# A change to a kernel

A Trainium2 kernel in raw Bass. Each change is traced through the code before it is run; then its result is given, and at the end why.

## The inputs

From the reference program:

~~~python
kernel_name = 'mk_sandwich_d4_jaxref_r4_51ba25'
~~~

The reference program's inputs, by name, type and shape:

~~~text
L0_attn_x: float32 [4, 1024, 256]
L0_attn_w_q: float32 [256, 256]
L0_attn_w_k: float32 [256, 256]
L0_attn_w_v: float32 [256, 256]
L0_attn_w_o: float32 [256, 256]
L0_ffn_W: float32 [256, 256]
L0_ffn_b: float32 [256]
L0_ffn_lora_down: float32 [4, 100]
L0_ffn_lora_up: float32 [50, 4]
L0_ffn_down_aux: float32 [100, 256]
L0_ffn_up_aux: float32 [256, 50]
L1_attn_Wq: float32 [256, 256]
L1_attn_bq: float32 [256]
L1_attn_Wk: float32 [256, 32]
L1_attn_bk: float32 [32]
L1_attn_Wv: float32 [256, 32]
L1_attn_bv: float32 [32]
L1_attn_Wo: float32 [256, 256]
L1_attn_bo: float32 [256]
L1_ffn_gate_w: float32 [256, 16]
L1_ffn_gate_b: float32 [16]
L1_ffn_shared_wg: float32 [256, 128]
L1_ffn_shared_wu: float32 [256, 128]
L1_ffn_shared_wd: float32 [128, 256]
L1_ffn_experts_wg: float32 [16, 256, 128]
L1_ffn_experts_wu: float32 [16, 256, 128]
L1_ffn_experts_wd: float32 [16, 128, 256]
L2_attn_in_proj_w: float32 [1024, 256]
L2_attn_conv_w: float32 [512, 1, 4]
L2_attn_conv_b: float32 [512]
L2_attn_x_proj_w: float32 [96, 512]
L2_attn_dt_proj_w: float32 [512, 64]
L2_attn_dt_proj_b: float32 [512]
L2_attn_A_log: float32 [512, 16]
L2_attn_D: float32 [512]
L2_attn_out_proj_w: float32 [256, 512]
L2_ffn_w1_w: float32 [1024, 256]
L2_ffn_w1_s: float32 [1024]
L2_ffn_w2_w: float32 [1024, 256]
L2_ffn_w2_s: float32 [1024]
L2_ffn_h1_w: float32 [1024, 1024]
L2_ffn_h1_s: float32 [1024]
L2_ffn_h2_w: float32 [1024, 1024]
L2_ffn_h2_s: float32 [1024]
L2_ffn_w3_w: float32 [256, 1024]
L2_ffn_w3_s: float32 [256]
L3_attn_Wq: float32 [256, 256]
L3_attn_Wk: float32 [256, 256]
L3_attn_Wv: float32 [256, 256]
L3_attn_Wo: float32 [256, 256]
L3_attn_rel_emb: float32 [32, 16]
L3_ffn_W1: float32 [1024, 256]
L3_ffn_b1: float32 [1024]
L3_ffn_W2: float32 [256, 1024]
L3_ffn_b2: float32 [256]
~~~

## The kernel

This version passes the check below. Parts that the changes do not touch are left out, as marked.

~~~python
from contextlib import ExitStack
import numpy as np
import concourse.bass as bass
from concourse import mybir
F32 = mybir.dt.float32
BF16 = mybir.dt.bfloat16
I32 = mybir.dt.int32
U32 = mybir.dt.uint32
ALU = mybir.AluOpType
ACT = mybir.ActivationFunctionType
AX = mybir.AxisListType.X
P = 128
BATCH, SEQ, D = 4, 1024, 256
TOKENS = BATCH * SEQ
TILES = TOKENS // P
KC = D // P
BT = 4
TB = BT * P
NB = TILES // BT
SEQ_TILES = SEQ // P
HEADS, HD = 16, 16
SPLIT = 6
STACK = SPLIT * HD
LN_EPS = 1e-5
def wait(eng, sem, value):
    if not isinstance(value, int) or value > 0:
        eng.wait_ge(sem, value)
# ... lines 28 to 39 left out
        self.ident = ctx.enter_context(nc.sbuf_tensor("ident", [P, P], F32))
        self.identb = ctx.enter_context(nc.sbuf_tensor("identb", [P, P], BF16))
# ... lines 42 to 44 left out
        self.psum = ctx.enter_context(nc.psum_tensor("banks", [P, 8, 512], F32))
class Scope:
    def __init__(self, nc, ctx, name):
        self.nc, self.ctx, self.name, self.sems = nc, ctx, name, []
        ctx.callback(self.release)
    def sb(self, name, shape, dt=F32):
        return self.ctx.enter_context(self.nc.sbuf_tensor(f"{self.name}_{name}", shape, dt))
    def sem(self, name):
        self.sems.append(self.nc.alloc_semaphore(f"{self.name}_{name}"))
        return self.sems[-1]
    def release(self):
        for sem in self.sems:
# ... lines 57 to 60 left out
        self.chip, self.nc = chip, chip.nc
# ... lines 62 to 87 left out
    def __init__(self, chip, s, source=None):
        self.chip, self.nc, self.source = chip, chip.nc, source
        self.rows = s.sb("pre_rows", [P, BT, D])
# ... lines 91 to 93 left out
        self.turned = s.sem("turned")
# ... lines 95 to 121 left out
    def __init__(self, chip, s, bank, source=None):
        self.chip, self.nc = chip, chip.nc
# ... lines 124 to 126 left out
        self.rows = s.sb("post_rows", [P, BT, D])
# ... lines 128 to 142 left out
        loaded, cleared = s.sem("loaded"), s.sem("cleared")
        block = ctx.enter_context(nc.Block())
        @block.sync
        def _(sp):
            sp.dma_start(chip.x[:], x_in.rearrange("(t p) d -> p t d", p=P)).then_inc(loaded, 16)
            sp.wait_ge(loaded, 16)
        @block.gpsimd
        def _(g):
            for t, fill in ((chip.ident, 0.0), (chip.identb, 0.0), (chip.ones, 1.0),
                            (chip.eps, LN_EPS), (chip.mhalf, -0.5)):
                nc.gpsimd.memset(t[:], fill)
            g.drain()
            for t in (chip.ident, chip.identb):
                nc.gpsimd.affine_select(out=t[:], in_=t[:], compare_op=ALU.not_equal, fill=1.0,
                                        base=0, pattern=[[-1, P]], channel_multiplier=1)
# ... lines 158 to 161 left out
        stored = s.sem("stored")
        block = ctx.enter_context(nc.Block())
        @block.sync
        def _(sp):
            sp.dma_start(x_out.rearrange("(t p) d -> p t d", p=P), chip.x[:]).then_inc(stored, 16)
            sp.wait_ge(stored, 16)
def projection(chip, name, weight, bias=None, source=None, lora=None):
# ... lines 169 to 174 left out
        loaded, weight_ready = s.sem("loaded"), s.sem("weight_ready")
# ... lines 176 to 185 left out
        block = ctx.enter_context(nc.Block())
        @block.sync
        def _(sp):
            sp.dma_start(w[:], weight.rearrange("(c p) n -> p c n", p=P)).then_inc(loaded, 16)
            if bias is not None:
                sp.dma_start(b[:], bias).then_inc(loaded, 16)
            if lora:
                for t, a in ((ld, down_t), (la, down_aux), (lu, up_t), (lx, up_aux_t)):
                    sp.dma_start(t[:], a).then_inc(loaded, 16)
# ... lines 195 to 234 left out
            def step(n, parity):
                if not (isinstance(n, int) and n == NB - 1):
                    pre.vector(v, n + 1)
                wait(v, projected, n + 1)
                post.vector(v, n)
            paired(v, NB, step)
        @block.gpsimd
        def _(g):
            pre.gpsimd(g, 0)
            def step(n, parity):
                if not (isinstance(n, int) and n == NB - 1):
                    pre.gpsimd(g, n + 1)
                post.gpsimd(g, n)
            paired(g, NB, step)
        @block.scalar
        def _(act):
            pre.scalar(act, 0, 0, projected, 0)
            pre.scalar(act, 1, 1, projected, 0)
            def step(n, parity):
                if not (isinstance(n, int) and n >= NB - 2):
                    pre.scalar(act, n + 2, parity, projected, n + 1)
            paired(act, NB, step)
class Parts:
# ... lines 258 to 260 left out
        self.parts = s.sb(name + "_parts", [P, 3, width], BF16)
    def vector(self, v, value, p=P):
        nc, rest, parts = self.nc, self.rest, self.parts
# ... lines 264 to 270 left out
def attention_inputs(chip, name, wq, wk, wv, scratch, v_sb, rope=None, scale=1.0):
    nc = chip.nc
    with ExitStack() as ctx:
# ... lines 274 to 277 left out
        loaded = s.sem("loaded")
# ... lines 279 to 282 left out
        stored = [s.sem("q_stored"), s.sem("k_stored")]
# ... lines 284 to 289 left out
        block = ctx.enter_context(nc.Block())
        @block.sync
        def _(sp):
# ... lines 293 to 297 left out
            def step(n, parity):
                for j in range(2):
                    wait(sp, cut[j], n + 1)
                    for part in range(3):
                        rows = scratch[j, part, :, bass.ds(n * TB, TB)]
                        for c in range(KC):
                            to = rows.rearrange("(h c e) t -> c h e t", c=KC, e=HD // KC)[c] if rope else \
                                rows[c * P:(c + 1) * P, :]
                            sp.dma_start(to, qk[j].parts[:, part, c * TB:(c + 1) * TB]).then_inc(stored[j], 16)
            paired(sp, NB, step)
            for j in range(2):
                sp.wait_ge(stored[j], 96 * NB)
# ... lines 310 to 333 left out
        def _(act):
            pre.scalar(act, 0, 0, v_done, 0)
            pre.scalar(act, 1, 1, v_done, 0)
            def step(n, parity):
                wait(act, v_done, n + 1)
                nc.scalar.copy(v_sb[:, bass.ds(n * BT, BT), :, 0:HD],
                               v_bank.rearrange("p k (h d) -> p k h d", d=HD)).then_inc(v_used, 1)
                if not (isinstance(n, int) and n >= NB - 2):
                    pre.scalar(act, n + 2, parity, v_done, n + 1)
            paired(act, NB, step)
        @block.gpsimd
        def _(g):
            nc.gpsimd.memset(v_sb[:, :, :, HD:HD + 1], 1.0)
            pre.gpsimd(g, 0)
            def step(n, parity):
                if not (isinstance(n, int) and n == NB - 1):
                    pre.gpsimd(g, n + 1)
            paired(g, NB, step)
        @block.vector
        def _(v):
# ... lines 354 to 356 left out
            def step(n, parity):
                if not (isinstance(n, int) and n == NB - 1):
                    pre.vector(v, n + 1)
                for j, done in ((0, q_done), (1, k_done)):
                    wait(v, done, n + 1)
                    if rope:
                        cs, sn = (t[:, parity * TB:(parity + 1) * TB] for t in (cos, sin))
                        re, im = banks[j][:, 0, :], banks[j][:, 1, :]
                        for o, (x1, y1, x2, y2, op) in enumerate(((re, cs, im, sn, ALU.subtract),
                                                                  (re, sn, im, cs, ALU.add))):
                            nc.vector.tensor_tensor(a[:], x1, y1, ALU.mult)
                            last = nc.vector.tensor_tensor(b[:], x2, y2, ALU.mult)
# ... lines 369 to 373 left out
                    else:
                        nc.vector.tensor_scalar(turned_qk[:], banks[j], scale if j == 0 else 1.0, None,
                                                ALU.mult).then_inc(used[j], 1)
                        v.drain()
                    wait(v, stored[j], n * 96)
                    qk[j].vector(v, turned_qk[:].rearrange("p c t -> p (c t)")).then_inc(cut[j], 1)
            paired(v, NB, step)
def attention_core(chip, name, scratch, v_sb, y, scale, bias=None):
    nc = chip.nc
# ... lines 383 to 417 stand in the diff
            base = (j * 3 + first) * part + batch * SEQ
            return bass.AP(tensor=scratch.tensor, offset=base + head * HD * TOKENS,
                           ap=[[stride * part, count], [TOKENS, HD], [1, SEQ]])
        @block.sync
        def _(sp):
# ... lines 423 to 429 stand in the diff
                    for g in groups:
                        sp.dma_start(stack[row:row + g[2] * HD, :], source(j, g, head, b))\
                            .then_inc(stacked[b], 16)
                        row += g[2] * HD
            def load_band(head):
                parity, at = head % 2, head * 2 * SEQ
                if not isinstance(head, int):
                    parity, at, loaded = bass.ds(sp.snap(parity), 1), sp.snap(at), sp.snap(32 * head)
                    sp.wait_ge(band_ready, loaded)
                    sp.wait_ge(band_used, loaded)
# ... lines 440 to 452 stand in the diff
                load(1, b)
            with sp.Fori(2, HEADS) as head:
                if bias:
# ... lines 456 to 632 stand in the diff
        s = Scope(nc, ctx, name)
        emb, hot = s.sb("emb", [buckets, HEADS]), s.sb("hot", [buckets, 4 * SEQ])
        vals = s.sb("vals", [HEADS, 4 * SEQ])
        loaded, made, copied, stored = s.sem("loaded"), s.sem("made"), s.sem("copied"), s.sem("stored")
        block = ctx.enter_context(nc.Block())
        @block.sync
# ... lines 639 to 649 stand in the diff
            for i in range(8):
                last = nc.tensor.matmul(chip.psum[0:HEADS, i, :], emb[:], hot[:, i * 512:(i + 1) * 512],
                                        start=True, stop=True)
            last.then_inc(made, 1)
        @block.vector
# ... lines 655 to 670 stand in the diff
    HT = hidden // P
    ROUND = 1.5 * 2 ** 23
    with ExitStack() as ctx:
        s = Scope(nc, ctx, name)
        wa, wb = s.sb("wa", [P, KC, hidden]), s.sb("wb", [P, HT, D])
        bias1, bias2 = s.sb("bias1", [P, HT]), s.sb("bias2", [1, D])
# ... lines 677 to 680 left out
        loaded, summed, totals, ternary = s.sem("loaded"), s.sem("summed"), s.sem("totals"), s.sem("ternary")
        hid_ready, hid_used, projected = s.sem("hid_ready"), s.sem("hid_used"), s.sem("projected")
        block = ctx.enter_context(nc.Block())
        @block.sync
        def _(sp):
            sp.dma_start(wa[:], w1.rearrange("(c p) n -> p c n", p=P)).then_inc(loaded, 16)
            sp.dma_start(wb[:], w2.rearrange("(c p) n -> p c n", p=P)).then_inc(loaded, 16)
            sp.dma_start(bias1[:], b1).then_inc(loaded, 16)
            sp.dma_start(bias2[:], b2).then_inc(loaded, 16)
# ... lines 690 to 716 left out
        def _(v):
            v.wait_ge(loaded, 64)
            for i, w in enumerate((wa, wb)):
                last = nc.vector.tensor_reduce(out=sums[:, i:i + 1], in_=w[:].rearrange("p a b -> p (a b)"),
                                               axis=AX, op=ALU.add, apply_absolute_value=True)
# ... lines 722 to 727 left out
            for i, w in enumerate((wa, wb)):
                flat = w[:].rearrange("p a b -> p (a b)")
# ... lines 730 to 740 left out
            def step(n, parity):
                if not (isinstance(n, int) and n == NB - 1):
                    pre.vector(v, n + 1)
                wait(v, projected, n + 1)
                post.vector(v, n)
            paired(v, NB, step)
        @block.gpsimd
        def _(g):
            pre.gpsimd(g, 0)
            def step(n, parity):
                if not (isinstance(n, int) and n == NB - 1):
                    pre.gpsimd(g, n + 1)
                post.gpsimd(g, n)
            paired(g, NB, step)
        @block.scalar
        def _(act):
            act.wait_ge(loaded, 64)
            pre.scalar(act, 0, 0, projected, 0)
            def step(n, parity):
                if not (isinstance(n, int) and n == NB - 1):
                    pre.scalar(act, n + 1, 1 - parity, hid_ready, n * HT)
                wait(act, projected, n)
                for j in range(HT):
                    wait(act, hid_ready, n * HT + j + 1)
                    nc.scalar.activation(h[:, j, :], chip.psum[:, 4 + j % 4, :], ACT.Gelu,
                                         bias=bias1[:, j:j + 1]).then_inc(hid_used, 1)
            paired(act, NB, step)
def gated_mlp(chip, name, w1, w2, h1, h2, w3, scales, s3):
# ... lines 769 to 771 left out
    with ExitStack() as ctx:
# ... lines 773 to 783 left out
        loaded, loaded_h = s.sem("loaded"), s.sem("loaded_h")
# ... lines 785 to 787 left out
        block = ctx.enter_context(nc.Block())
        @block.sync
        def _(sp):
            for t, a in ((wa, w1), (wb, w2)):
                sp.dma_start(t[:], a.rearrange("(c p) n -> p c n", p=P)).then_inc(loaded, 16)
            sp.dma_start(sc[:], scales).then_inc(loaded, 16)
            sp.dma_start(so[:], bass.AP(tensor=s3.tensor, offset=0, ap=[[0, P], [1, D]])).then_inc(loaded, 16)
            for t, a in ((wh[0], h1), (wh[1], h2), (wo, w3)):
                sp.dma_start(t[:], a.rearrange("(c p) n -> p c n", p=P)).then_inc(loaded_h, 16)
# ... lines 797 to 834 left out
        def _(act):
            act.wait_ge(loaded, 64)
            pre.scalar(act, 0, 0, projected, 0)
            def step(n, parity):
                for j in range(HT):
                    wait(act, pair_ready, n * HT + j + 1)
                    wait(act, pair_used, n * HT + j - 1)
                    nc.scalar.activation(gate[:, j % 2, :], chip.psum[:, 4 + 2 * (j % 2), :], ACT.Silu,
                                         scale=sc[:, 0, j:j + 1]).then_inc(gate_ready, 1)
# ... lines 844 to 880 left out
            def step(n, parity):
                if not (isinstance(n, int) and n == 0):
                    post.gpsimd(g, n - 1)
                if not (isinstance(n, int) and n == NB - 1):
                    pre.gpsimd(g, n + 1)
# ... lines 886 to 909 left out
        loaded, loaded_w = s.sem("loaded"), s.sem("loaded_w")
# ... lines 911 to 913 left out
        block = ctx.enter_context(nc.Block())
        @block.sync
        def _(sp):
            sp.dma_start(gw[:], gate_w.rearrange("(c p) n -> p c n", p=P)).then_inc(loaded, 16)
            sp.dma_start(gb[:], gate_b).then_inc(loaded, 16)
            sp.dma_start(iota[:], bass.AP(tensor=iota_row.tensor, offset=0, ap=[[0, P], [1, experts]]))\
                .then_inc(loaded, 16)
            sp.dma_start(w[:], w_up).then_inc(loaded_w, 16)
            sp.dma_start(wo[:], wd.rearrange("e p n -> p e n")).then_inc(loaded_w, 16)
# ... lines 923 to 1033 left out
        def _(g):
            pre.gpsimd(g, 0)
            def step(n, parity):
                if not (isinstance(n, int) and n == NB - 1):
                    pre.gpsimd(g, n + 1)
                post.gpsimd(g, n)
            paired(g, NB, step)
def windowed_inputs(chip, name, w_in, b_in, k_bias, v_bias, scratch, k_scratch, v_scratch, window):
    nc = chip.nc
    KV = k_scratch.shape[1]
    half, padded, v_rows = window // 2, SEQ + window, v_scratch.shape[1]
# ... lines 1045 to 1052 left out
        loaded, zeroed = s.sem("loaded"), s.sem("zeroed")
        q_done, kv_done, q_used, k_used = s.sem("q_done"), s.sem("kv_done"), s.sem("q_used"), s.sem("k_used")
        v_ready, q_cut, k_cut = s.sem("v_ready"), s.sem("q_cut"), s.sem("k_cut")
# ... lines 1056 to 1060 left out
        block = ctx.enter_context(nc.Block())
# ... lines 1062 to 1102 left out
        def _(g):
            nc.gpsimd.memset(zeros[:], 0.0).then_inc(zeroed, 1)
            pre.gpsimd(g, 0)
            def step(n, parity):
                if not (isinstance(n, int) and n == NB - 1):
                    pre.gpsimd(g, n + 1)
            paired(g, NB, step)
# ... lines 1110 to 1139 left out
            def step(n, parity):
                wait(act, kv_done, n + 1)
                if not (isinstance(n, int) and n < 2):
                    pairs = n // 2 if isinstance(n, int) else (n - parity) // 2
                    wait(act, v_stored[parity], 16 * pairs)
                nc.scalar.copy(v_f[:, parity], v_bank).then_inc(v_ready, 1)
                if not (isinstance(n, int) and n >= NB - 2):
                    pre.scalar(act, n + 2, parity, kv_done, n + 1)
# ... lines 1148 to 1169 left out
def windowed_core(chip, name, scratch, k_scratch, v_scratch, y, window, band_mask):
# ... lines 1171 to 1175 left out
    KEYS = P + window
# ... lines 1177 to 1179 left out
        q_st = [s.sb(f"q_st{i}", [P, SEQ], BF16) for i in range(BATCH)]
        k_st = s.sb("k_st", [P, GROUPS, BATCH, padded], BF16)
        v_sb = s.sb("v", [P, BATCH, CH, KV])
        mask = s.sb("mask", [P, KEYS], BF16)
        probs = [s.sb(f"probs{i}", [P, BT, KEYS]) for i in range(2)]
        near, rest = [s.sb(f"near{i}", [P, BT, P]) for i in range(2)], [s.sb(f"rest{i}", [P, BT, P]) for i in range(2)]
        negmax, sums, inv = s.sb("negmax", [P, 2, BT]), s.sb("sums", [P, 2, BT]), s.sb("inv", [P, BT])
        loaded = s.sem("loaded")
        stacked = [s.sem(f"stacked{i}") for i in range(BATCH)]
        scored, max_ready, exp_ready = s.sem("scored"), s.sem("max_ready"), s.sem("exp_ready")
        turned, near_ready, rest_ready = s.sem("turned"), s.sem("near_ready"), s.sem("rest_ready")
        pv_done, pv_used = s.sem("pv_done"), s.sem("pv_used")
# ... lines 1192 to 1195 left out
        block = ctx.enter_context(nc.Block())
# ... lines 1197 to 1324 left out
def selective_scan(chip, name, a):
    nc = chip.nc
    inner, states = a["log"].shape[1] * P, a["log"].shape[2]
# ... lines 1328 to 1331 left out
    with ExitStack() as ctx:
# ... lines 1333 to 1348 left out
        loaded, decay_ready, decay_exp = s.sem("loaded"), s.sem("decay_ready"), s.sem("decay_exp")
# ... lines 1350 to 1359 left out
        block = ctx.enter_context(nc.Block())
        @block.sync
        def _(sp):
            for t, src in ((w_in, a["w_in"].rearrange("(c p) n -> p c n", p=P)),
                           (w_x, a["w_x"].rearrange("(c p) n -> p c n", p=P)), (w_dt, a["w_dt"]),
                           (w_out, a["w_out"].rearrange("(c p) n -> p c n", p=P)), (taps, a["taps"]),
                           (conv_b, a["conv_b"]), (dt_b, a["dt_b"]), (skip, a["skip"]), (decay, a["log"])):
                sp.dma_start(t[:], src).then_inc(loaded, 16)
# ... lines 1368 to 1476 left out
        def _(v):
# ... lines 1478 to 1486 left out
            def step(n, parity):
# ... lines 1488 to 1504 left out
                nc.vector.tensor_scalar(t3[:], t2[:], 1.0, None, ALU.add).then_inc(one_ready, 1)
# ... lines 1506 to 1516 left out
                nc.vector.tensor_tensor(u[:], dt[:], xs[:], ALU.mult).then_inc(u_ready, 1)
                def scan(k):
# ... lines 1519 to 1522 left out
                    nc.vector.tensor_tensor_scan(out=h[:, k % 2], data0=da[:, k % 2], data1=dbx[:, k % 2],
                                                 initial=start, op0=ALU.mult, op1=ALU.add).then_inc(h_ready, 1)
# ... lines 1525 to 1546 left out
                nc.vector.tensor_tensor(t1[:], t1[:], zs[:], ALU.mult).then_inc(y_ready, 1)
# ... lines 1548 to 1551 left out
def build(nc, a, out):
    with ExitStack() as ctx:
        chip = Chip(nc, ctx)
        load_tokens(chip, a["x"])
        scratch = nc.dram_tensor("qk_parts", (2, 3, D, TOKENS), BF16).ap()
        if "L0_attn" in PHASES:
            with ExitStack() as own:
                y = own.enter_context(nc.sbuf_tensor("l0_y", [P, TILES, D], F32))
                with ExitStack() as inner:
                    v_sb = inner.enter_context(nc.sbuf_tensor("l0_v", [P, TILES, HEADS, HD + 1], F32))
# ... lines 1562 to 1568 left out
        if "L1_attn" in PHASES:
            window = 64
            padded = SEQ + window
            k_scratch = nc.dram_tensor("k_parts", (3, 2 * HD, BATCH, padded), BF16).ap()
            v_scratch = nc.dram_tensor("v_padded", (BATCH, -(-padded // P) * P, 2 * HD), F32).ap()
            with ExitStack() as own:
                y = own.enter_context(nc.sbuf_tensor("l1_y", [P, TILES, D], F32))
                windowed_inputs(chip, "l1q", a["l1_w"], a["l1_bq"], a["l1_bk"], a["l1_bv"], scratch,
                                k_scratch, v_scratch, window)
                windowed_core(chip, "l1s", scratch, k_scratch, v_scratch, y, window, a["l1_mask"])
                projection(chip, "l1o", a["l1_wo"], a["l1_bo"], source=y)
        if "L1_ffn" in PHASES:
            mixture(chip, "l1f", a["l1f_gate_w"], a["l1f_gate_b"], a["l1f_up"], a["l1f_wd"], a["iota"])
        if "L2_attn" in PHASES:
            selective_scan(chip, "l2s", {n[4:]: v for n, v in a.items() if n.startswith("l2s_")})
        if "L2_ffn" in PHASES:
# ... lines 1585 to 1591 stand in the diff
                with ExitStack() as inner:
# ... lines 1593 to 1601 stand in the diff
        store_tokens(chip, out)
def layout(i):
    t = lambda m: np.ascontiguousarray(np.asarray(m).T)
    row = lambda m: np.ascontiguousarray(np.asarray(m).reshape(1, -1))
    cols = lambda m: np.asarray(m).reshape(-1, P).T
    a = {"x": np.asarray(i["L0_attn_x"]).reshape(TOKENS, D)}
    a.update(l0f_w=t(i["L0_ffn_W"]), l0f_b=row(i["L0_ffn_b"]), l0f_down=t(i["L0_ffn_lora_down"]),
             l0f_down_aux=np.asarray(i["L0_ffn_down_aux"]), l0f_up=t(i["L0_ffn_lora_up"]),
             l0f_up_aux=t(i["L0_ffn_up_aux"]))
    halves = lambda m: np.ascontiguousarray(
        np.asarray(m).reshape(HEADS, HD // 2, 2, D).transpose(3, 2, 0, 1).reshape(D, D))
    a.update(l0_wq=halves(i["L0_attn_w_q"]), l0_wk=halves(i["L0_attn_w_k"]), l0_wv=t(i["L0_attn_w_v"]),
             l0_wo=t(i["L0_attn_w_o"]))
    angle = np.power(np.float32(10000.0), np.float32(2.0) * np.arange(HD // 2, dtype=np.float32) / np.float32(HD))
    theta = np.arange(SEQ, dtype=np.float32)[None, :] * np.tile(angle, HEADS)[:, None]
    a.update(rope_cos=np.cos(theta), rope_sin=np.sin(theta))
    a.update(l3_wq=t(i["L3_attn_Wq"]), l3_wk=t(i["L3_attn_Wk"]), l3_wv=t(i["L3_attn_Wv"]), l3_wo=t(i["L3_attn_Wo"]),
             l3_rel=np.asarray(i["L3_attn_rel_emb"]))
# ... lines 1620 to 1644 left out
def buckets(distance):
    n = np.abs(distance)
    far = 8 + (np.log(np.maximum(n, 1).astype(np.float32) / np.float32(8)) / np.float32(np.log(16.0))
# ... lines 1648 to 1660 left out
~~~

## The check

Each version is built for the chip and then run in the instruction-level simulator with its race detector on. The run must end, and the outputs must be finite and agree with the reference within bounds. A version can fail by a data race, a semaphore race, a deadlock, NaN or inf, wrong values, a read of memory that it has not written, or a refusal by the build. The simulator fills memory that was never written with NaN and refuses most reads of bytes that still belong to an earlier tile. The race detector takes semaphore waits and drains, with what follows from them, as order. Queue order serves between TensorE's matmuls and transposes, except in the row-tile case below; on another engine it does not order a compute instruction's write after an earlier compute instruction's read, whatever the distance. It also counts as data races, when nothing orders them, two engines on one PSUM bank and 32-partition quadrant, reads included; two matmuls from different row tiles of one tiling mode into one bank and quadrant; and two Pool instructions in which different Q7 cores both read or both write the same 16 partitions, the cores being counted from each operand's start partition. A wait on an engine's compute instruction covers its earlier compute instructions. Most reads of SBUF or PSUM bytes last written under another tensor's name are refused, padding included.

## Change 1, to the kernel above

~~~diff
--- before.py
+++ after.py
@@ -383,35 +383,55 @@
     items = HEADS * BATCH
     QT = SEQ_TILES
     SLOTS = BATCH
-    BW = SEQ + (QT - 1) * P
+    NEAR = 3 * P
+    KINDS = 3
     with ExitStack() as ctx:
         s = Scope(nc, ctx, name)
         q_st = [s.sb(f"q_st{i}", [P, SEQ], BF16) for i in range(SLOTS)]
         k_st = [s.sb(f"k_st{i}", [P, SEQ], BF16) for i in range(SLOTS)]
         probs = [s.sb(f"probs{i}", [P, QT, SEQ]) for i in range(2)]
+        vs = [s.sb(f"vs{i}", [P, QT, HD + 1]) for i in range(2)]
+        turned_from = s.sb("turned_from", [P, SEQ])
         negmax = s.sb("negmax", [P, QT])
         nm = s.sb("nm", [P, 2, QT], BF16)
-        rsum = s.sb("rsum", [P, QT])
-        trash = s.sb("trash", [P, SEQ], BF16) if bias else None
+        rsum = s.sb("rsum", [P, QT // 2, BATCH])
         stacked = [s.sem(f"stacked{i}") for i in range(SLOTS)]
-        ones_ready = s.sem("ones_ready")
-        stack_used = s.sem("stack_used")
+        ones_ready, oT_zeroed = s.sem("ones_ready"), s.sem("oT_zeroed")
         s1_ready, s1_used = s.sem("s1_ready"), s.sem("s1_used")
         s2_ready, s2_used = s.sem("s2_ready"), s.sem("s2_used")
         max_ready = s.sem("max_ready")
         row_turned, row_ready = s.sem("row_turned"), s.sem("row_ready")
-        pv_done, pv_used = s.sem("pv_done"), s.sem("pv_used")
+        v_ready = s.sem("v_ready")
+        pv_done, evacuated = s.sem("pv_done"), s.sem("evacuated")
+        turned, normed = s.sem("turned"), s.sem("normed")
         if bias:
-            band = chip.x[:].rearrange("p t d -> p (t d)")[:, 0:4 * BW]\
-                .rearrange("p (h j c) -> p h j c", h=2, j=2)
+            band = s.sb("band", [P, 2, 2, NEAR])
+            far = s.sb("far", [P, HEADS, KINDS])
+            far_now = [s.sb(f"far_now{i}", [P, KINDS]) for i in range(2)]
+            parts = s.sb("parts", [P, QT, KINDS])
+            far_ready = s.sem("far_ready")
             band_ready = s.sem("band_ready")
             band_used = s.sem("band_used")
             biased = s.sem("biased")
-        s1 = [chip.psum[:, 2 * i:2 * i + 2, :].rearrange("p b t -> p (b t)") for i in range(2)]
-        s2 = [chip.psum[:, 4 + i, :] for i in range(2)]
+        s1 = chip.psum[:, 0:2, :].rearrange("p b t -> p (b t)")
+        s2 = [chip.psum[:, 2 + i, :] for i in range(2)]
+        outT = [chip.psum[:, 4 + i, :] for i in range(2)]
         row_bank = chip.psum[:, 6, :].bitcast(BF16)
-        out = chip.psum[:, 7, 0:QT * (HD + 1)].rearrange("p (t d) -> p t d", d=HD + 1)
+        out = chip.psum[:, 7, :].rearrange("p (t b d) -> p t b d", t=QT // 2, b=BATCH)
         block = ctx.enter_context(nc.Block())
+        def near(t):
+            first = SEQ - (t + 2) * P
+            lo = max(0, first)
+            return lo, min(SEQ, first + NEAR), lo - first
+        def pieces(t, half):
+            lo, hi = half * 512, (half + 1) * 512
+            if not bias:
+                return [(1, lo, hi)]
+            n0, n1, _ = near(t)
+            cuts = [(0, lo, min(hi, n0)), (2, max(lo, n1), hi), (1, max(lo, n0), min(hi, n1))]
+            return [c for c in cuts if c[1] < c[2]]
+        NEARS = [(t, half) for t in range(QT) for half in range(2)
+                 if any(kind == 1 for kind, _, _ in pieces(t, half))]
         def source(j, parts, head, batch):
             first, stride, count = parts
             part = D * TOKENS
@@ -423,7 +443,7 @@
             def load(head, b, first=False):
                 it = head * BATCH + b
                 if not first:
-                    wait(sp, stack_used, it - SLOTS + 1)
+                    wait(sp, s2_ready, (it - SLOTS + 1) * 2 * QT)
                 for j, stack, groups in ((0, q_st[b], ((0, 1, 3), (0, 1, 2), (0, 1, 1))),
                                          (1, k_st[b], ((0, 0, 3), (1, 0, 2), (2, 0, 1)))):
                     row = 0
@@ -440,13 +460,18 @@
                 for j in range(2):
                     rows = bias[1 - j]
                     sp.dma_start(band[:, parity, j, :],
-                                 bass.AP(tensor=rows.tensor, offset=rows.offset + at,
-                                         ap=[[1, P], [1, BW]])).then_inc(band_ready, 16)
+                                 bass.AP(tensor=rows.tensor, offset=rows.offset + SEQ - 2 * P + at,
+                                         ap=[[1, P], [1, NEAR]])).then_inc(band_ready, 16)
             if bias:
+                rows = bias[0]
                 load_band(0)
             for b in range(BATCH):
                 load(0, b, True)
             if bias:
+                for kind, at in ((0, 2 * SEQ - 2), (2, 0)):
+                    sp.dma_start(far[:, :, kind:kind + 1],
+                                 bass.AP(tensor=rows.tensor, offset=rows.offset + at,
+                                         ap=[[0, P], [2 * SEQ, HEADS], [1, 1]])).then_inc(far_ready, 16)
                 sp.wait_ge(band_ready, 32)
                 load_band(1)
             for b in range(BATCH):
@@ -456,177 +481,220 @@
                     load_band(head)
                 for b in range(BATCH):
                     load(head, b)
-        def columns(row, half):
+        def columns(row, lo, hi):
             if not bias:
-                return row[:, half * 512:(half + 1) * 512]
-            end = SEQ - 1 - (half + 1) * 512
-            return row[:, SEQ - 1 - half * 512:end if end >= 0 else None:-1]
+                return row[:, lo:hi]
+            end = SEQ - 1 - hi
+            return row[:, SEQ - 1 - lo:end if end >= 0 else None:-1]
         def moving(stack, rows, half):
-            return columns(stack[0:rows, :], half)
+            return columns(stack[0:rows, :], half * 512, (half + 1) * 512)
         def steps(eng, step):
-            step(-1, 3, (1,))
-            step(0, 0, (1, 2))
+            step(-2, 2, "b")
+            step(-1, 3, "ab")
+            step(0, 0, "ab2")
             for m in range(1, 5):
-                step(m, m % 4, (1, 2, 3))
+                step(m, m % 4, "ab23")
             with eng.Fori(1, items // 4 - 1) as i:
                 for m in range(1, 5):
-                    step(4 * i + m, m % 4, (1, 2, 3))
-            for m in range(items - 3, items - 1):
-                step(m, m % 4, (1, 2, 3))
-            step(items - 1, 3, (2, 3))
-            step(items, 0, (3,))
+                    step(4 * i + m, m % 4, "ab23t" if m == 1 else "ab23")
+            step(items - 3, 1, "ab23t")
+            step(items - 2, 2, "a23")
+            step(items - 1, 3, "23")
+            step(items, 0, "3")
+            step(items + 1, 1, "t")
         def head_of(it, b):
             return it // BATCH if isinstance(it, int) else (it - b) // BATCH
+        def tile(it, m, slot, passes):
+            if slot % 2 or ("b" if slot >= 8 else "a") not in passes:
+                return None
+            ahead = 2 if slot >= 8 else 1
+            return it + ahead, (m + ahead) % 4, (slot // 2 + 4) % 8
         @block.tensor
         def _(pe):
+            def pass1(item, b, t):
+                if t == 0:
+                    wait(pe, stacked[b], 96 * (head_of(item, b) + 1))
+                wait(pe, s1_used, item * QT + t)
+                for half in range(2):
+                    last = nc.tensor.matmul(s1[:, half * 512:(half + 1) * 512],
+                                            q_st[b][0:STACK, t * P:(t + 1) * P],
+                                            moving(k_st[b], STACK, half), start=True, stop=True)
+                last.then_inc(s1_ready, 1)
+            def rows(item):
+                wait(pe, max_ready, item + 1)
+                wait(pe, row_ready, item)
+                for t in range(QT):
+                    last = nc.tensor.transpose(row_bank[STACK:STACK + 2, t * P:(t + 1) * P],
+                                               nm[:, :, t], chip.identb[:])
+                last.then_inc(row_turned, 1)
+            def pass2(item, b, t, half):
+                if t == 0 and half == 0:
+                    wait(pe, row_ready, item + 1)
+                    wait(pe, ones_ready, 1)
+                wait(pe, s2_used, item * 2 * QT + 2 * t + half - 1)
+                nc.tensor.matmul(s2[half], k_st[b][0:STACK + 2, t * P:(t + 1) * P],
+                                 moving(q_st[b], STACK + 2, half), start=True, stop=True)\
+                    .then_inc(s2_ready, 1)
+            def pass3(item, b, half, kt):
+                if kt == 0:
+                    wait(pe, v_ready, item + 1)
+                    wait(pe, evacuated, item * 2 + half - 1)
+                wait(pe, s2_used, item * 2 * QT + 2 * kt + half + 1)
+                last = nc.tensor.matmul(outT[half][b * 32:b * 32 + HD + 1, :], vs[b % 2][:, kt, :],
+                                        probs[b % 2][:, kt, half * 512:(half + 1) * 512],
+                                        start=(kt == 0), stop=(kt == QT - 1))
+                if kt == QT - 1:
+                    last.then_inc(pv_done, 1)
+            def turn(head, part):
+                wait(pe, evacuated, 2 * BATCH * (head + 1))
+                wait(pe, normed, 2 * head + part)
+                for j in range(QT // 2):
+                    t = part * (QT // 2) + j
+                    last = nc.tensor.transpose(out[:, j], turned_from[:, t * P:(t + 1) * P], chip.ident[:])
+                last.then_inc(turned, 1)
             def step(it, m, passes):
-                nxt, b1, b2, b3 = it + 1, (m + 1) % 4, m, (m + 3) % 4
-                prev = it - 1
-                def pass1(t):
-                    if 1 not in passes:
-                        return
-                    if t == 0:
-                        wait(pe, stacked[b1], 96 * (head_of(nxt, b1) + 1))
-                    wait(pe, s1_used, nxt * QT + t - 1)
-                    for half in range(2):
-                        last = nc.tensor.matmul(s1[t % 2][:, half * 512:(half + 1) * 512],
-                                                q_st[b1][0:STACK, t * P:(t + 1) * P],
-                                                moving(k_st[b1], STACK, half),
-                                                start=True, stop=True)
-                    last.then_inc(s1_ready, 1)
-                def rows():
-                    if 2 not in passes:
-                        return
-                    wait(pe, max_ready, it + 1)
-                    wait(pe, row_ready, it)
-                    for t in range(QT):
-                        last = nc.tensor.transpose(row_bank[STACK:STACK + 2, t * P:(t + 1) * P],
-                                                   nm[:, :, t], chip.identb[:])
-                    last.then_inc(row_turned, 1)
-                def pass2(t):
-                    if 2 not in passes:
-                        return
-                    if t == 0:
-                        wait(pe, row_ready, it + 1)
-                        wait(pe, ones_ready, 1)
-                    for half in range(2):
-                        wait(pe, s2_used, it * 2 * QT + 2 * t + half - 1)
-                        last = nc.tensor.matmul(s2[half], k_st[b2][0:STACK + 2, t * P:(t + 1) * P],
-                                                moving(q_st[b2], STACK + 2, half),
-                                                start=True, stop=True)
-                        last.then_inc(s2_ready, 1)
-                        if t == QT - 1 and half == 1:
-                            pe.drain()
-                            pe.sem_inc(stack_used, 1)
-                def pass3(t):
-                    if 3 not in passes:
-                        return
-                    if t == 0:
-                        wait(pe, s2_used, (prev + 1) * 2 * QT)
-                        wait(pe, pv_used, prev)
-                    h = head_of(prev, b3)
-                    for kt in range(QT):
-                        last = nc.tensor.matmul(out[:, t, :],
-                                                probs[m_par(b3)][:, kt, t * P:(t + 1) * P],
-                                                v_sb[:, b3 * QT + kt, h, :],
-                                                start=(kt == 0), stop=(kt == QT - 1))
-                    if t == QT - 1:
-                        last.then_inc(pv_done, 1)
-                pass1(0)
-                pass1(1)
-                pass3(0)
-                rows()
-                pass3(1)
-                pass3(2)
-                pass2(0)
-                for t in range(2, QT):
-                    pass1(t)
-                    pass2(t - 1)
-                    if t + 1 < QT:
-                        pass3(t + 1)
-                pass2(QT - 1)
-            m_par = lambda b: b % 2
+                for slot in range(16):
+                    job = tile(it, m, slot, passes)
+                    if job:
+                        pass1(*job)
+                    if slot in (2, 6) and "t" in passes:
+                        turn(head_of(it - 2, 3), slot // 4)
+                    if slot == 11 and "a" in passes:
+                        rows(it + 1)
+                    if "3" in passes:
+                        pass3(it - 1, (m + 3) % 4, slot // 8, slot % 8)
+                    if "2" in passes:
+                        pass2(it, m, slot // 2, slot % 2)
             steps(pe, step)
         @block.vector
         def _(v):
             for i in range(SLOTS):
                 last = nc.vector.memset(k_st[i][STACK:STACK + 2, :], 1.0)
             last.then_inc(ones_ready, 1)
+            nc.vector.memset(turned_from[:], 0.0).then_inc(oT_zeroed, 1)
             if bias:
+                nc.vector.memset(far[:, :, 1:2], 0.0)
+                nc.vector.memset(parts[:], 3e38)
+                v.drain()
                 v.sem_inc(band_used, 32)
+                v.wait_ge(far_ready, 32)
+            def band_at(item, b, j, lo, width):
+                head = head_of(item, b)
+                return band[:, head % 2 if isinstance(head, int) else bass.ds(head % 2, 1), j, lo:lo + width]
+            def maximum(item, b, t):
+                if t == 0:
+                    v.drain()
+                    if bias and b == 0:
+                        wait(v, band_ready, 32 * (head_of(item, b) + 1))
+                wait(v, s1_ready, item * QT + t + 1)
+                if not bias:
+                    nc.vector.tensor_reduce(out=negmax[:, t:t + 1], in_=s1, axis=AX, op=ALU.max,
+                                            negate=True).then_inc(s1_used, 1)
+                    return
+                lo, hi, at = near(t)
+                nc.vector.tensor_tensor(s1[:, lo:hi], s1[:, lo:hi], band_at(item, b, 0, at, hi - lo), ALU.add)
+                for kind, c0, c1 in ((0, 0, lo), (2, hi, SEQ)):
+                    if c0 < c1:
+                        nc.vector.tensor_reduce(out=parts[:, t, kind:kind + 1], in_=s1[:, c0:c1], axis=AX,
+                                                op=ALU.max, negate=True)
+                v.drain()
+                nc.vector.tensor_reduce(out=parts[:, t, 1:2], in_=s1[:, lo:hi], axis=AX, op=ALU.max,
+                                        negate=True).then_inc(s1_used, 1)
+            def add_bias(item, b, t, half):
+                for kind, c0, c1 in pieces(t, half):
+                    if kind != 1:
+                        continue
+                    part = s2[half][:, c0 - half * 512:c1 - half * 512]
+                    lo, _, at = near(t)
+                    wait(v, s2_ready, item * 2 * QT + 2 * t + half + 1)
+                    nc.vector.tensor_tensor(part, part, band_at(item, b, 1, at + c0 - lo, c1 - c0), ALU.add)\
+                        .then_inc(biased, 1)
+                if (t, half) == NEARS[-1] and b == BATCH - 1:
+                    v.drain()
+                    v.sem_inc(band_used, 32)
+            def cut_maximum(item, b):
+                v.drain()
+                if bias:
+                    head = head_of(item, b)
+                    at = head if isinstance(head, int) else bass.ds(head, 1)
+                    flat = far[:, at, :] if isinstance(head, int) else \
+                        far[:, at, :].rearrange("p o k -> p (o k)")
+                    wait(v, s2_used, (item - 1) * 2 * QT)
+                    nc.vector.tensor_copy(far_now[b % 2][:], flat)
+                    v.drain()
+                    nc.vector.tensor_tensor(parts[:], parts[:], far_now[b % 2][:].unsqueeze(1)
+                                            .to_broadcast([P, QT, KINDS]), ALU.subtract)
+                    v.drain()
+                    nc.vector.tensor_reduce(out=negmax[:], in_=parts[:], axis=AX, op=ALU.min)
+                    nc.vector.memset(parts[:, 0:2, 2:3], 3e38)
+                    nc.vector.memset(parts[:, QT - 2:QT, 0:1], 3e38)
+                    v.drain()
+                wait(v, row_turned, item)
+                nc.vector.tensor_copy(nm[:, 0, :], negmax[:])
+                v.drain()
+                nc.vector.tensor_tensor(nm[:, 1, :], negmax[:], nm[:, 0, :], ALU.subtract)\
+                    .then_inc(max_ready, 1)
+            def copy_v(item, b):
+                h = head_of(item, b)
+                wait(v, pv_done, 2 * (item - 1))
+                nc.vector.tensor_copy(vs[b % 2][:], v_sb[:, b * QT:(b + 1) * QT, h, :]).then_inc(v_ready, 1)
+            def normalise(head, part):
+                v.drain()
+                wait(v, turned, 2 * head + part + 1)
+                nc.vector.reciprocal(rsum[:], out[:, :, :, HD])
+                v.drain()
+                rows = y[:, :, bass.ds(head * HD, HD)].rearrange("p (b t) d -> p t b d", b=BATCH)
+                nc.vector.tensor_tensor(rows[:, part * QT // 2:(part + 1) * QT // 2], out[:, :, :, 0:HD],
+                                        rsum[:].unsqueeze(3).to_broadcast([P, QT // 2, BATCH, HD]),
+                                        ALU.mult).then_inc(normed, 1)
             def step(it, m, passes):
-                nxt, b1, b3 = it + 1, (m + 1) % 4, (m + 3) % 4
-                prev = it - 1
-                def band_at(item, b, j, lo, width):
-                    head = head_of(item, b)
-                    return band[:, head % 2 if isinstance(head, int) else bass.ds(head % 2, 1), j, lo:lo + width]
-                def maximum(t):
-                    if 1 not in passes:
-                        return
-                    if bias and t == 0 and b1 == 0:
-                        wait(v, band_ready, 32 * (head_of(nxt, b1) + 1))
-                    wait(v, s1_ready, nxt * QT + t + 1)
-                    if bias:
-                        nc.vector.tensor_tensor(s1[t % 2], s1[t % 2],
-                                                band_at(nxt, b1, 0, t * P, SEQ), ALU.add)
-                        v.drain()
-                    nc.vector.tensor_reduce(out=negmax[:, t:t + 1], in_=s1[t % 2], axis=AX, op=ALU.max,
-                                            negate=True).then_inc(s1_used, 1)
-                def add_bias(t):
-                    if not bias or 2 not in passes:
-                        return
-                    for half in range(2):
-                        wait(v, s2_ready, it * 2 * QT + 2 * t + half + 1)
-                        last = nc.vector.tensor_tensor(
-                            s2[half], s2[half], band_at(it, m, 1, t * P + half * 512, 512), ALU.add)
-                        last.then_inc(biased, 1)
-                    if t == QT - 1 and m == BATCH - 1:
-                        v.drain()
-                        v.sem_inc(band_used, 32)
-                def cut_maximum():
-                    if 1 not in passes:
-                        return
-                    v.drain()
-                    nc.vector.tensor_copy(nm[:, 0, :], negmax[:])
-                    v.drain()
-                    nc.vector.tensor_tensor(nm[:, 1, :], negmax[:], nm[:, 0, :], ALU.subtract)\
-                        .then_inc(max_ready, 1)
-                def normalise():
-                    if 3 not in passes:
-                        return
-                    wait(v, pv_done, prev + 1)
-                    nc.vector.reciprocal(rsum[:], out[:, :, HD])
-                    v.drain()
-                    h = head_of(prev, b3)
-                    nc.vector.tensor_tensor(y[:, b3 * QT:(b3 + 1) * QT, bass.ds(h * HD, HD)], out[:, :, 0:HD],
-                                            rsum[:].unsqueeze(2).to_broadcast([P, QT, HD]), ALU.mult)\
-                        .then_inc(pv_used, 1)
-                v.drain()
-                maximum(0)
-                maximum(1)
-                for t in range(2, QT):
-                    add_bias(t - 2)
-                    maximum(t)
-                cut_maximum()
-                add_bias(QT - 2)
-                add_bias(QT - 1)
-                normalise()
+                for slot in range(16):
+                    if slot == 8 and "a" in passes:
+                        cut_maximum(it + 1, (m + 1) % 4)
+                    job = tile(it, m, slot, passes)
+                    if job:
+                        maximum(*job)
+                    if slot in (4, 8) and "t" in passes:
+                        normalise(head_of(it - 2, 3), slot // 8)
+                    if slot == 12 and "2" in passes:
+                        copy_v(it, m)
+                    if bias and "2" in passes:
+                        add_bias(it, m, slot // 2, slot % 2)
             steps(v, step)
         @block.scalar
         def _(act):
+            act.wait_ge(oT_zeroed, 1)
+            def exponential(item, b, t, half):
+                mine = pieces(t, half)
+                if t == 0 and half == 0:
+                    wait(act, pv_done, 2 * (item - 1))
+                wait(act, s2_ready, item * 2 * QT + 2 * t + half + 1)
+                for kind, c0, c1 in mine:
+                    if bias and kind == 1:
+                        wait(act, biased, item * len(NEARS) + NEARS.index((t, half)) + 1)
+                    add = {} if kind == 1 else {"bias": far_now[b % 2][:, 2 - kind:3 - kind]}
+                    last = nc.scalar.activation(columns(probs[b % 2][:, t, :], c0, c1),
+                                                s2[half][:, c0 - half * 512:c1 - half * 512],
+                                                ACT.Exp, scale=scale, **add)
+                last.then_inc(s2_used, 1)
+            def evacuate(item, b, half):
+                wait(act, pv_done, 2 * item + half + 1)
+                if b == 0:
+                    wait(act, turned, 2 * head_of(item, b))
+                nc.scalar.copy(turned_from[b * 32:b * 32 + HD + 1, half * 512:(half + 1) * 512],
+                               outT[half][b * 32:b * 32 + HD + 1, :]).then_inc(evacuated, 1)
             def step(it, m, passes):
-                if 2 not in passes:
-                    return
-                wait(act, row_turned, it + 1)
-                nc.scalar.copy(q_st[m][STACK:STACK + 2, :], row_bank[STACK:STACK + 2, :]).then_inc(row_ready, 1)
-                wait(act, pv_done, it - 1)
-                for t in range(QT):
-                    for half in range(2):
-                        wait(act, biased if bias else s2_ready, it * 2 * QT + 2 * t + half + 1)
-                        nc.scalar.activation(columns(probs[m % 2][:, t, :], half), s2[half],
-                                             ACT.Exp, scale=scale).then_inc(s2_used, 1)
+                for slot in range(16):
+                    if "2" in passes:
+                        exponential(it, m, slot // 2, slot % 2)
+                    if slot in (9, 15) and "3" in passes:
+                        evacuate(it - 1, (m + 3) % 4, slot // 10)
+                    if slot == 12 and "a" in passes:
+                        wait(act, row_turned, it + 2)
+                        nc.scalar.copy(q_st[(m + 1) % 4][STACK:STACK + 2, :], row_bank[STACK:STACK + 2, :])\
+                            .then_inc(row_ready, 1)
             steps(act, step)
-def bias_tables(chip, name, rel_emb, onehot, tables, spill):
+def bias_tables(chip, name, rel_emb, onehot, tables):
     nc = chip.nc
     buckets = rel_emb.shape[0]
     with ExitStack() as ctx:
@@ -639,11 +707,10 @@
         def _(sp):
             sp.dma_start(emb[:], rel_emb).then_inc(loaded, 16)
             sp.dma_start(hot[:], onehot).then_inc(loaded, 16)
-            sp.dma_start(spill, chip.x[:]).then_inc(stored, 16)
             sp.wait_ge(copied, 1)
             sp.dma_start(tables.rearrange("j h i -> h j i"), vals[:].rearrange("h (j i) -> h j i", j=2))\
                 .then_inc(stored, 16)
-            sp.wait_ge(stored, 32)
+            sp.wait_ge(stored, 16)
         @block.tensor
         def _(pe):
             pe.wait_ge(loaded, 32)
@@ -655,16 +722,6 @@
         def _(v):
             v.wait_ge(made, 1)
             nc.vector.tensor_copy(vals[:].rearrange("h (b i) -> h b i", b=8), chip.psum[0:HEADS]).then_inc(copied, 1)
-def reload_tokens(chip, name, spill):
-    nc = chip.nc
-    with ExitStack() as ctx:
-        s = Scope(nc, ctx, name)
-        loaded = s.sem("loaded")
-        block = ctx.enter_context(nc.Block())
-        @block.sync
-        def _(sp):
-            sp.dma_start(chip.x[:], spill).then_inc(loaded, 16)
-            sp.wait_ge(loaded, 16)
 def ternary_mlp(chip, name, w1, b1, w2, b2):
     nc = chip.nc
     hidden = w1.shape[1]
@@ -1585,7 +1642,6 @@
             gated_mlp(chip, "l2f", a["l2f_w1"], a["l2f_w2"], a["l2f_h1"], a["l2f_h2"], a["l2f_w3"],
                       a["l2f_scales"], a["l2f_s3"])
         if "L3_attn" in PHASES:
-            spill = nc.dram_tensor("tokens", (P, TILES, D), F32).ap()
             tables = nc.dram_tensor("bias_tables", (2, HEADS, 2 * SEQ), F32).ap()
             with ExitStack() as own:
                 y = own.enter_context(nc.sbuf_tensor("l3_y", [P, TILES, D], F32))
@@ -1593,9 +1649,8 @@
                     v_sb = inner.enter_context(nc.sbuf_tensor("l3_v", [P, TILES, HEADS, HD + 1], F32))
                     attention_inputs(chip, "l3q", a["l3_wq"], a["l3_wk"], a["l3_wv"], scratch, v_sb,
                                      scale=HD ** -0.5)
-                    bias_tables(chip, "l3b", a["l3_rel"], a["onehot"], tables, spill)
+                    bias_tables(chip, "l3b", a["l3_rel"], a["onehot"], tables)
                     attention_core(chip, "l3s", scratch, v_sb, y, 1.0, bias=(tables[0], tables[1]))
-                    reload_tokens(chip, "l3r", spill)
                 projection(chip, "l3o", a["l3_wo"], source=y)
         if "L3_ffn" in PHASES:
             ternary_mlp(chip, "l3f", a["l3f_w1"], a["l3f_b1"], a["l3f_w2"], a["l3f_b2"])
~~~

### Trace

1. Hunks in order.
 - Setup: single `s1` (banks 0-1), `s2` (banks 2-3), `outT` (4-5), `out` (7, as 4x4x32). New SBUF `vs`, `turned_from`, `band`, `far`, `far_now`, `parts`. New semaphores `v_ready`, `evacuated`, `turned`, `normed`, `oT_zeroed`, `far_ready`; `stack_used`, `pv_used`, `trash` go.
 - `near`, `pieces`, `NEARS`: split each 512-column half into far-left, near and far-right.
 - Sync: stack reload waits on `s2_ready`; short band loads, two `far` loads.
 - Schedule: 16 slots per step, items two ahead.
 - TensorE, VectorE and ScalarE bodies rewritten.
 - `bias_tables` loses `spill`; `reload_tokens` and its callers go.

2. Schedule. `tile` gives item it+1, t=4..7 at slots 0,2,4,6 and item it+2, t=0..3 at slots 8..14. `step(-2, 2, "b")` yields item 0, b=0, t=0..3; step -1 yields item 0, t=4..7 and item 1, t=0..3. Steps 61 ("ab23t") and 62 ("a23") yield item 63's two parts. "t" occurs at it=5,...,57 in the loop, at 61 and at 65, giving heads 0..15 once each. All items and heads are covered.

3. Does the schedule deadlock? TensorE slot k `pass2` waits `s2_used >= 16it+k-1`, which is ScalarE slot k-2. That needs VectorE `add_bias` at slot k-2, behind a `maximum` whose `s1_ready` comes from TensorE at or before slot k-2. `rows(it+1)` at slot 11 needs `max_ready` from VectorE slot 8; VectorE gets there with TensorE through slot 7. ScalarE's row copy at slot 12 needs slot 11's transposes. `evacuate` at slot 9 needs `pv_done` 2(it-1)+1, posted by TensorE slot 7; at slot 15 it needs TensorE slot 15, where `pass3` is issued. No cycle appears.

4. Stack reuse. `wait(sp, s2_ready, (it - SLOTS + 1) * 2 * QT)`: for item 4 the value is 16, so all of item 0's `pass2` is complete. Its `pass1` is earlier on TensorE, and the wait covers it. The removed `stack_used` is replaced.

5. Output path. `pass3` half 0 of item n waits `evacuated >= 2n-1`, half 1 waits 2n: item n-1's same half has been copied out. Outputs sit at partitions b*32..b*32+16, one quadrant per b. `turn` waits 8(head+1) evacuations and `normed >= 2head+part`; `normalise` waits `turned >= 2head+part+1`. `evacuate` with b=0 waits `turned >= 2*head` before overwriting `turned_from`. Rows 17..31 of each quadrant are read by the transposes; `memset(turned_from[:], 0.0)` wrote them and ScalarE waits `oT_zeroed`. Bank 7 alternates cleanly between TensorE and VectorE.

6. `vs` and `probs`. `copy_v(it)` waits `pv_done >= 2(it-1)`, so item it-2, which used the same parity, is finished; `exponential` has the same wait. Without bias `pieces` returns one piece, so the first layer's core has one activation per half and VectorE never touches `s2`. That call holds.

7. Bias counts. t=0: near 768..1024; t=3: 384..768; t=4: 256..640; t=7: 0..256 with `at`=128. `NEARS` is (0,1),(1,1),(2,1),(3,0),(3,1),(4,0),(4,1),(5,0),(6,0),(7,0): ten per item, each with one near piece, matching `biased`, `item * len(NEARS) + index + 1`. `band_used` grows by 32 after (7,0) of b=3. The counts agree.

8. Is ScalarE kept off a bank that VectorE is still changing? Take item 0, t=0, half=1, bank 3. `pieces(0,1)` is [(0,512,768),(1,768,1024)], far piece first. `exponential` waits `s2_ready >= 2` and takes the far piece at once. Only inside the loop, for `kind == 1`, does it execute `wait(act, biased, ...)`. So ScalarE reads bank 3 columns 0..255 on `s2_ready` alone.
 VectorE, in `add_bias(0, 0, 0, 1)`, waits the same `s2_ready >= 2` and runs `nc.vector.tensor_tensor(part, part, band_at(...), ALU.add)`, reading and writing bank 3 columns 256..511 on all 128 partitions.

9. Could another semaphore order those two? `biased` is posted by this very add and is waited only by the second activation. `s2_used` is posted by the last piece, after both. VectorE's wait on `s2_used` in `cut_maximum` concerns earlier items. Neither engine waits for the other before its access. The Trainium skill's PSUM page says a different address in one bank and quadrant still collides, reads included. This recurs wherever a half mixes far and near, such as (2,1) with kinds 2 and 1.

10. Would the column split excuse it? No: the guard is by bank and quadrant, and both operands span the four quadrants of bank 3. This is a bank conflict under the check, and the printed lines leave it unordered on every schedule.

11. A second place: `cut_maximum`. `tensor_reduce(out=negmax[:], in_=parts[:], ...)` reads `parts`; then `nc.vector.memset(parts[:, 0:2, 2:3], 3e38)` writes inside it, with the next `v.drain()` only after both memsets. Queue order on VectorE does not order a write after an earlier read, so this also counts as a data race. The other VectorE overwrites in the new code have drains or a semaphore chain before them: `negmax`, `nm`, `far_now`, `rsum`.

12. `s1` with bias: the add touches the near columns and the two far reductions touch other columns; a drain precedes the near reduction, and only that posts `s1_used`. One engine owns those banks then, and TensorE waits. `far` column 1 is memset to 0 and drained; columns 0 and 2 arrive by DMA under `far_ready >= 32`. `parts` is filled with 3e38 before use, so nothing unwritten is read.

13. Space. Major terms per partition: `probs` 65536, stacks 16384, `y` 32768, `v_sb` 34816, tokens 32768, `band` 6144, `turned_from` 4096, `vs` 1088: 193600 bytes, against about 212992 usable. Small left-out constants come on top, with no sign of overflow. `chip.x` is no longer borrowed for the band, so dropping the spill and reload is consistent.

14. Weighing. Synchronisation in the unbiased core closes and no deadlock or refusal shows. In the biased core, the `parts` overwrite is reached first, in `cut_maximum` for item 0; the bank conflict on bank 3 follows at item 0, t=0, half 1. Both are missing orderings on any schedule, and both are data races. The forecast is a data race.

Verdict before the run: it fails with a data race (chance of passing: 4 in 100).

### Result

The version was refused by the build.

~~~text
ValueError: Your last dimension for l3s_far ap.ap=[[48, 128], [3, 16]] isn't contiguous! This results in O(n) DMAs for 1 element each. Fix or silence with `dma_start(..., allow_slow_non_contiguous=True)` or `with nc.allow_non_contiguous_dma(reason=...)`, which add [1, 1] padding
  line 1713, in kernel: build(nc, args, out)
  line 1653, in build: attention_core(chip, "l3s", scratch, v_sb, y, 1.0, bias=(tables[0], tables[1]))
  line 441, in attention_core: @block.sync
  line 472, in _: sp.dma_start(far[:, :, kind:kind + 1],
~~~

## Trying a fix

The new `far` loads set off the refusal. The message shows `l3s_far` as `[[48, 128], [3, 16]]`: 128 partitions of 16 * 3 = 48 elements, then 16 heads three elements apart. `kind:kind + 1` keeps one element per head, so after the unit dimension no contiguous last dimension remains; the source's `[1, 1]` over a step of `2 * SEQ` has the same shape. A repair needs a real contiguous run on both sides. Two elements per head, into a fourth column, supply it; transposing `far` alone would leave the source strided. Column 1 then receives a neighbour from the table, so its zero must follow `far_ready`. The build never reached the races of steps 8 and 11, which the same change brought; both are mended here with a `biased` wait ahead of every piece of a half that has a near one, and a drain.

~~~diff
--- before.py
+++ after.py
@@ -407,6 +407,6 @@
         if bias:
             band = s.sb("band", [P, 2, 2, NEAR])
-            far = s.sb("far", [P, HEADS, KINDS])
-            far_now = [s.sb(f"far_now{i}", [P, KINDS]) for i in range(2)]
+            far = s.sb("far", [P, HEADS, KINDS + 1])
+            far_now = [s.sb(f"far_now{i}", [P, KINDS + 1]) for i in range(2)]
             parts = s.sb("parts", [P, QT, KINDS])
             far_ready = s.sem("far_ready")
@@ -470,7 +470,7 @@
             if bias:
                 for kind, at in ((0, 2 * SEQ - 2), (2, 0)):
-                    sp.dma_start(far[:, :, kind:kind + 1],
+                    sp.dma_start(far[:, :, kind:kind + 2],
                                  bass.AP(tensor=rows.tensor, offset=rows.offset + at,
-                                         ap=[[0, P], [2 * SEQ, HEADS], [1, 1]])).then_inc(far_ready, 16)
+                                         ap=[[0, P], [2 * SEQ, HEADS], [1, 2]])).then_inc(far_ready, 16)
                 sp.wait_ge(band_ready, 32)
                 load_band(1)
@@ -574,9 +574,9 @@
             nc.vector.memset(turned_from[:], 0.0).then_inc(oT_zeroed, 1)
             if bias:
+                v.wait_ge(far_ready, 32)
                 nc.vector.memset(far[:, :, 1:2], 0.0)
                 nc.vector.memset(parts[:], 3e38)
                 v.drain()
                 v.sem_inc(band_used, 32)
-                v.wait_ge(far_ready, 32)
             def band_at(item, b, j, lo, width):
                 head = head_of(item, b)
@@ -623,8 +623,9 @@
                     nc.vector.tensor_copy(far_now[b % 2][:], flat)
                     v.drain()
-                    nc.vector.tensor_tensor(parts[:], parts[:], far_now[b % 2][:].unsqueeze(1)
+                    nc.vector.tensor_tensor(parts[:], parts[:], far_now[b % 2][:, 0:KINDS].unsqueeze(1)
                                             .to_broadcast([P, QT, KINDS]), ALU.subtract)
                     v.drain()
                     nc.vector.tensor_reduce(out=negmax[:], in_=parts[:], axis=AX, op=ALU.min)
+                    v.drain()
                     nc.vector.memset(parts[:, 0:2, 2:3], 3e38)
                     nc.vector.memset(parts[:, QT - 2:QT, 0:1], 3e38)
@@ -670,7 +671,7 @@
                     wait(act, pv_done, 2 * (item - 1))
                 wait(act, s2_ready, item * 2 * QT + 2 * t + half + 1)
+                if bias and (t, half) in NEARS:
+                    wait(act, biased, item * len(NEARS) + NEARS.index((t, half)) + 1)
                 for kind, c0, c1 in mine:
-                    if bias and kind == 1:
-                        wait(act, biased, item * len(NEARS) + NEARS.index((t, half)) + 1)
                     add = {} if kind == 1 else {"bias": far_now[b % 2][:, 2 - kind:3 - kind]}
                     last = nc.scalar.activation(columns(probs[b % 2][:, t, :], c0, c1),
~~~

Both sides of each `far` load now end in `[1, 2]`, inside a table row of `2 * SEQ`, and the two loads fill disjoint column pairs. The added columns cost 72 bytes per partition. The moved `biased` wait keeps its count and was already due before the half's last piece, so it closes no cycle. The main remaining risks are a biased-path access pattern or race that the refusal kept hidden, and wrong values from the far constants. Chance of passing: 77 in 100.

The patched version failed with a data race.

~~~text
RaceCondition: Single-core race (core 0)
WRITE(l3s_probs1) without proper synchronization with prior op READ(l3s_probs1) which is PE instruction #15532, but this WRITE is only synchronized with PE instructions through #15524.
Prior Instruction I-25167 :  PE Matmult wait:S[l3s_s2_used]>=1023 out=[dt.float32@banks_set+395264:[[4096, 17], [1, 512]]] in=[dt.float32@l3s_probs1_set+7168:[[8192, 128], [1, 512]], dt.float32@l3s_vs1_set+119:[[136, 128], [1, 17]]] start_tensor_calc=False stop_tensor_calc=True tile_size=(128, 32) tile_position=(0, 96)  update:S[l3s_pv_done]++1
Current Instruction I-27530 : ACT Activation wait:S[l3s_s2_ready]>=1024 out=[dt.float32@l3s_probs1_set+7679:[[8192, 128], [-1, 512]]] in=[dt.float32@banks_set+1536:[[4096, 128], [1, 512]], dt.float32@l3s_far_now1_set:[[4, 128], [1, 1]], 1, 0] func=ActivationFunctionType.Exp  update:S[l3s_s2_used]++1
~~~

### A second try, on top of the first

The build refusal is gone; a second fault, hidden behind it, now shows. `probs1` with `>=1023` is `pass3` of item 63, half 0, `kt` 7: 63 * 16 + 14 + 1. It reads columns 0 to 511 (`+7168`, 512). The ScalarE instruction waits `s2_ready` >= 1024, so it is item 63, t 7, half 1. With bias, `columns(row, 512, 1024)` runs backwards from column 511 (`+7679`, step -1) and writes just those columns. So half 0 of `pass3` consumes what half 1 of ScalarE makes, yet its wait counts half 0 only. Earlier `pass2` waits of the next item hid this; item 63 has none after it and stops at 1022. The repair has to count both halves: `2 * kt + 2`, which also serves the unbiased order.

~~~diff
--- before.py
+++ after.py
@@ -540,5 +540,5 @@
                     wait(pe, v_ready, item + 1)
                     wait(pe, evacuated, item * 2 + half - 1)
-                wait(pe, s2_used, item * 2 * QT + 2 * kt + half + 1)
+                wait(pe, s2_used, item * 2 * QT + 2 * kt + 2)
                 last = nc.tensor.matmul(outT[half][b * 32:b * 32 + HD + 1, :], vs[b % 2][:, kt, :],
                                         probs[b % 2][:, kt, half * 512:(half + 1) * 512],
~~~

For item 63, `kt` 7, half 0 now waits for 1024, after the reported write. Half 1 keeps its count. No cycle opens: `pass3` runs one step after all of its item's `pass2` matmuls, and ScalarE reaches that item's sixteenth exponential before its `evacuate` of the same item. The reported pair lies near the end of the biased core, so few orderings remain untried there; wrong values, above all from the mirrored far constants, are the main risk. Chance of passing: 88 in 100.

The patched version passed the check.

The passing run confirms that the build takes the two-element runs and that the checked values agree, though the patched version was not run on a chip. The patch cures the fault and both `far` loads stay. The message also offers `allow_slow_non_contiguous=True`, so the contiguous run on both sides was one way past the refusal and not the only one, as the first try had it. It gives up the overlap of far exponentials with the near add in one bank, and unbiased half 0 waits one count more. The drain and the moved `biased` wait were not tested alone, so their need is not proven by a run.

## Why change 1 failed

The builder judges a DMA by its access pattern while it traces the kernel, before any ordering is examined. The Trainium skill's DMA page supports the reason: a strided last dimension lowers to one descriptor per element. Before the change the build refused no load, and the band rows ended in `[1, BW]`.

The second fault has its own rule: a consumer must wait for the producer of the columns it reads, not for the same half number. The old `pass3` was safe under reversal because it waited for the whole item, `(prev + 1) * 2 * QT`.

On a chip. The build refuses this version, so no program exists and nothing reaches a chip.

The trace in hindsight. Step 12 went wrong: "columns 0 and 2 arrive by DMA under `far_ready >= 32`". It checked the semaphore count and took the DMA's shape as legal. Step 14's "no deadlock or refusal shows" rests on the same omission.

The faults in steps 8 to 11 were never reported by a run, because both were mended before the kernel first built. They follow from the check's rules, and the patched version has neither.

No step put the reversed `columns` beside the wait in `pass3`. The wait `2 * kt + half + 1` reaches 15 of an item's 16 counts at `kt` 7, half 0. In the last item no `pass2` of a following item supplies the missing one, and the first try left that wait as it was.

To carry over. When a change adds or reshapes a DMA, write out the access pattern of each side with unit dimensions dropped and check that the last step is 1, or that the call explicitly allows a non-contiguous one, before tracing any semaphore.
